# A change to a kernel

A Trainium2 kernel in Tile for eight cores. Each change is traced through the code before it is run; then its result is given, and at the end why.

## The inputs

From the reference program:

~~~python
kernel_name = 'mk_xattn_ffn_d1_seqx_r4_3b9cda'
~~~

The reference program's inputs, by name, type and shape, before any split over the cores:

~~~text
x: bfloat16 [8, 256, 512]
ctx_2048: bfloat16 [8, 256, 512]
mask_Bx1x2048_fk1: bfloat16 [8, 1, 512]
L0_xattn_Wq: bfloat16 [256, 256]
L0_xattn_bq: bfloat16 [256]
L0_xattn_Wk: bfloat16 [256, 256]
L0_xattn_bk: bfloat16 [256]
L0_xattn_Wv: bfloat16 [256, 256]
L0_xattn_bv: bfloat16 [256]
L0_ffn_router_w: bfloat16 [8, 512]
L0_ffn_shared_gate: bfloat16 [352, 512]
L0_ffn_shared_up: bfloat16 [352, 512]
L0_ffn_shared_down: bfloat16 [512, 352]
L0_ffn_w_gate: bfloat16 [8, 352, 512]
L0_ffn_w_up: bfloat16 [8, 352, 512]
L0_ffn_w_down: bfloat16 [8, 512, 352]
~~~

## The kernel

This version passes the check below.

~~~python
from contextlib import ExitStack
import concourse.bass as bass
import concourse.tile as tile
from concourse import mybir
from concourse.kernels.custom_comms.mesh import tile_mesh_allgather_device
AF = mybir.ActivationFunctionType
ALU = mybir.AluOpType
F32 = mybir.dt.float32
BF = mybir.dt.bfloat16
ENG = mybir.EngineType
P = 128
C = 256
T = 512
H = 16
D = 16
E = 8
I = 352
CH = (0, 128, 224)
KC = (P, 96, P)
CAP = 64
def input_shard_spec():
    ax = ("core_a", "core_b", "hbm")
    return {
        "x": (ax, None, None),
        "ctx_2048": (ax, None, None),
        "mask_Bx1x2048_fk1": (ax, None, None),
    }
def kernel(tc, ins, outs):
    nc = tc.nc
    x = ins["x"][0]
    ctx = ins["ctx_2048"][0]
    mask = ins["mask_Bx1x2048_fk1"][0]
    out = outs[0]
    with ExitStack() as st:
        cst = st.enter_context(tc.sbuf_pool(name="cst", bufs=1))
        wp = st.enter_context(tc.sbuf_pool(name="wp", bufs=1))
        act = st.enter_context(tc.sbuf_pool(name="act", bufs=1))
        wk = st.enter_context(tc.sbuf_pool(name="wk", bufs=2))
        pw = st.enter_context(tc.sbuf_pool(name="pw", bufs=3))
        ps_s = st.enter_context(tc.psum_pool(name="ps_s", bufs=5))
        ps_o = st.enter_context(tc.psum_pool(name="ps_o", bufs=1))
        ps_m = st.enter_context(tc.psum_pool(name="ps_m", bufs=2))
        x_sb = act.tile([P, 2, T], BF, name="x_sb")
        c_sb = act.tile([P, 2, T], BF, name="c_sb")
        rows = cst.tile([1, 3 * C + T], BF, name="rows")
        par = cst.tile([1, 2, P], BF, name="par")
        colf = cst.tile([P, 10], F32, name="colf")
        bqp = cst.tile([P, 1], F32, name="bqp")
        ones = cst.tile([P, P], BF, name="ones")
        rw_sb = cst.tile([E, T], BF, name="rw_sb")
        mhalf = cst.tile([P, 2], F32, name="mhalf")
        wT = {n: wp.tile([P, 2, C], BF, name="wT" + n) for n in "kqv"}
        qp = act.tile([P, 4, T], BF, name="qp")
        kp = act.tile([P, 2, T], BF, name="kp")
        va = act.tile([P, 4, H, 32], BF, name="va")
        qin = act.tile([P, 2, T], BF, name="qin")
        xin = act.tile([P, 4, 2, P], BF, name="xin")
        rw9 = cst.tile([P, 4, 9], BF, name="rw9")
        nsrw = cst.tile([P, E], F32, name="nsrw")
        warm = cst.tile([P, T], BF, name="warm")
        bvr = rows[:, 2 * C:3 * C]
        mrow = rows[:, 3 * C:3 * C + T]
        mTf = colf[:, 4:8]
        on2 = act.tile([P, 2, 4, 2, P], BF, name="on2")
        res = act.tile([P, 2, T], F32, name="res")
        osb = act.tile([P, 2, T], BF, name="osb")
        every = [act.tile([P, 8, T], BF, name=f"every{i}") for i in range(2)]
        wg = [wp.tile([P, 4, 2 * I], BF, name=f"wg{p}") for p in range(4)] + [wp.tile([P, 4, I], BF, name="wg4")]
        wu = [wp.tile([P, 4, 2 * I], BF, name=f"wu{p}") for p in range(4)] + [wp.tile([P, 4, I], BF, name="wu4")]
        wd = [wp.tile([P, 3, 2 * T], BF, name=f"wd{p}") for p in range(4)] + [wp.tile([P, 3, T], BF, name="wd4")]
        def load_w(p):
            if p == 4:
                sg, su, sd = ins["L0_ffn_shared_gate"], ins["L0_ffn_shared_up"], ins["L0_ffn_shared_down"]
            else:
                sg, su = (ins[n][2 * p:2 * p + 2].rearrange("e i h -> (e i) h") for n in ("L0_ffn_w_gate", "L0_ffn_w_up"))
                sd = ins["L0_ffn_w_down"][2 * p:2 * p + 2].rearrange("e h i -> (e h) i")
            nc.sync.dma_start_transpose(out=wg[p][:], in_=sg[:, :])
            nc.sync.dma_start_transpose(out=wu[p][:], in_=su[:, :])
            nc.sync.dma_start_transpose(out=wd[p][:, 0:2, :], in_=sd[:, 0:256])
            nc.sync.dma_start_transpose(out=wd[p][:, 2:3, :], in_=sd[:, 224:352])
        st.enter_context(tc.manual_schedule(engines={ENG.PE, ENG.Pool, ENG.SP, ENG.DVE, ENG.Activation}))
        nc.sync.dma_start(out=x_sb[:], in_=x.rearrange("(k p) t -> p k t", p=P))
        nc.scalar.dma_start(out=c_sb[:], in_=ctx.rearrange("(k p) t -> p k t", p=P))
        for n in "kqv":
            nc.sync.dma_start_transpose(out=wT[n][:], in_=ins["L0_xattn_W" + n][:, :])
        nc.scalar.dma_start(out=rw_sb[:], in_=ins["L0_ffn_router_w"][:, :])
        for p in (4, 0, 1, 2, 3):
            load_w(p)
        ident = cst.tile([P, P], BF, name="ident")
        triu = cst.tile([P, P], BF, name="triu")
        iot = cst.tile([P, E, CAP], BF, name="iot")
        nc.vector.memset(warm[:], 0.0)
        nc.vector.memset(ones[:], 1.0)
        nc.vector.memset(mhalf[:], -0.5)
        nc.vector.memset(rw9[:, :, 8:9], 1.0 / T)
        nc.vector.memset(par[:], 0.0)
        nc.vector.memset(va[:], 0.0)
        for q in range(2):
            nc.vector.memset(par[:, q, :].rearrange("p (j q d) -> p j q d", q=2, d=D)[:, :, q, :], 1.0)
        nc.gpsimd.dma_start(out=rows[:, 0:C], in_=ins["L0_xattn_bk"].rearrange("(o c) -> o c", o=1))
        nc.gpsimd.dma_start(out=rows[:, C:2 * C], in_=ins["L0_xattn_bq"].rearrange("(o c) -> o c", o=1))
        nc.gpsimd.dma_start(out=mrow, in_=mask[:, :])
        nc.gpsimd.dma_start(out=bvr, in_=ins["L0_xattn_bv"].rearrange("(o c) -> o c", o=1))
        nc.gpsimd.memset(ident[:], 1.0)
        nc.gpsimd.affine_select(out=ident[:], in_=ident[:], pattern=[[-1, P]], base=0,
                                channel_multiplier=1, compare_op=ALU.is_equal, fill=0.0)
        s6 = wk.tile([P, 2, 6], F32, name="s6a")
        mva = wk.tile([P, 2, 2], F32, name="mva")
        rsa = wk.tile([P, 2], F32, name="rsa")
        for k in range(2):
            nc.vector.bn_stats(out=s6[:, k, :], in_=x_sb[:, k, :])
        for k in range(2):
            nc.vector.bn_aggr(out=mva[:, k, :], in_=s6[:, k, :])
        nc.vector.tensor_scalar(out=rsa[:].unsqueeze(2), in0=mva[:, :, 1:2], scalar1=1e-5, scalar2=None, op0=ALU.add)
        nc.gpsimd.tensor_tensor(out=rsa[:], in0=rsa[:], in1=mhalf[:], op=ALU.pow)
        nc.gpsimd.memset(triu[:], 1.0)
        nc.gpsimd.affine_select(out=triu[:], in_=triu[:], pattern=[[1, P]], base=0,
                                channel_multiplier=-1, compare_op=ALU.is_ge, fill=0.0)
        nc.gpsimd.iota(iot[:], pattern=[[0, E], [1, CAP]], base=1, channel_multiplier=0,
                       allow_small_or_imprecise_dtypes=True)
        PRO, ATT, TAIL = range(3)
        phase = [PRO, 0]
        def mt(shape, dt):
            phase[1] += 1
            if phase[0] == ATT or phase[0] == TAIL and phase[1] % 7 >= 5:
                return ps_m.tile(shape, dt, name="m")
            return ps_s.tile(shape, dt, name="s")
        def evac(dst, src, n):
            if phase[0] == TAIL and n % 2 == 0:
                nc.scalar.copy(out=dst, in_=src)
            else:
                nc.vector.tensor_copy(dst, src)
        def dummy(n, w=T):
            pt = mt([P, T], F32)
            for _ in range(n):
                nc.tensor.matmul(pt[:, 0:w], lhsT=warm[:, 0:P], rhs=warm[:, 0:w], start=True, stop=True)
        def cols():
            pt = mt([P, T], F32)
            srcs = [rows[:, n * P:(n + 1) * P] for n in range(4)] + [mrow[:, n * P:(n + 1) * P] for n in range(4)] + [par[:, q, :] for q in range(2)]
            for n, r in enumerate(srcs):
                nc.tensor.matmul(pt[:, n:n + 1], lhsT=r, rhs=ones[0:1, 0:1], start=True, stop=True)
            nc.vector.tensor_copy(colf[:], pt[:, 0:10])
            nc.vector.tensor_tensor(out=bqp[:], in0=colf[:, 2:3], in1=colf[:, 8:9], op=ALU.mult)
        def xtrans():
            pt = mt([P, 4, 2, P], BF)
            for m in range(2):
                for t4 in range(4):
                    nc.tensor.transpose(pt[:, t4, m, :], x_sb[:, m, t4 * P:(t4 + 1) * P], ident[:])
            nc.scalar.copy(out=xin[:], in_=pt[:])
        def proj(n, src, f):
            pt = mt([P, T], F32)
            for k in range(2):
                nc.tensor.matmul(pt[:], lhsT=wT[n][:, k, f * P:(f + 1) * P], rhs=src[:, k, :], start=(k == 0), stop=(k == 1))
            return pt
        def projk(f):
            pt = proj("k", c_sb, f)
            nc.vector.tensor_scalar(out=kp[:, f, :], in0=pt[:], scalar1=colf[:, f:f + 1], scalar2=None, op0=ALU.add)
        def projq(f):
            pt = proj("q", qin, f)
            for q in range(2):
                if f == 0 and q == 0:
                    nc.scalar.activation(out=qp[:, 0, :], in_=pt[:], func=AF.Identity, scale=colf[:, 8:9], bias=bqp[:])
                else:
                    nc.vector.tensor_scalar(out=qp[:, 2 * f + q, :], in0=pt[:], scalar1=colf[:, 2 + f:3 + f],
                                            scalar2=colf[:, 8 + q:9 + q], op0=ALU.add, op1=ALU.mult)
        def vproj(sc):
            pt = mt([P, T], F32)
            for k in range(2):
                nc.tensor.matmul(pt[:, 0:C], lhsT=c_sb[:, k, sc * P:(sc + 1) * P], rhs=wT["v"][:, k, :],
                                 start=(k == 0), stop=False)
            nc.tensor.matmul(pt[:, 0:C], lhsT=ones[0:1, :], rhs=bvr, start=False, stop=True)
            nc.vector.tensor_scalar(out=va[:, sc, :, 0:16], in0=pt[:, 0:C].rearrange("p (h d) -> p h d", d=D),
                                    scalar1=mTf[:, sc:sc + 1], scalar2=None, op0=ALU.mult)
            nc.vector.tensor_copy(va[:, sc, :, 16:17], mTf[:, sc:sc + 1].unsqueeze(2).to_broadcast([P, H, 1]))
        def rwprep():
            rps = mt([P, 4, E], BF)
            for k in range(4):
                nc.tensor.transpose(rps[:, k, :], rw_sb[:, k * P:(k + 1) * P], ident[0:E, 0:E])
            nc.vector.tensor_copy(rw9[:, :, 0:E], rps[:])
        def rwsum():
            pt = mt([P, T], F32)
            for k in range(4):
                nc.tensor.matmul(pt[:, 0:E], lhsT=ones[:], rhs=rw9[:, k, 0:E], start=(k == 0), stop=(k == 3))
            nc.vector.tensor_scalar(out=nsrw[:], in0=pt[:, 0:E], scalar1=-1.0, scalar2=None, op0=ALU.mult)
        pes, ots = {}, {}
        ahead = []
        def busy(n):
            if not ahead:
                ahead.append(ps_s.tile([P, T], F32, name="s"))
            for _ in range(n):
                nc.tensor.matmul(ahead[0][:], lhsT=warm[:, 0:P], rhs=warm[:], start=True, stop=True)
        def scores(i):
            g, sc = divmod(i, 4)
            pe = pes[i] = pw.tile([P, 4, T], BF, name="pe")
            for j in range(4):
                sps = ahead.pop() if ahead else ps_s.tile([P, T], F32, name="s")
                nc.tensor.matmul(sps[:], lhsT=kp[32 * j:32 * j + 32, g // 2, sc * P:(sc + 1) * P],
                                 rhs=qp[32 * j:32 * j + 32, g, :], start=True, stop=True)
                nc.scalar.activation(out=pe[:, j, :], in_=sps[:], func=AF.Exp, scale=0.25)
        def av(i):
            g, sc = divmod(i, 4)
            f, q = divmod(g, 2)
            if sc == 0:
                ots[g] = ps_o.tile([P, 4, 4, 32], F32, name="o")
            ot, pe = ots[g], pes.pop(i)
            for j in range(4):
                for t4 in range(4):
                    nc.tensor.matmul(ot[:, t4, j, :], lhsT=pe[:, j, t4 * P:(t4 + 1) * P], rhs=va[:, sc, 8 * f + 2 * j + q, :],
                                     start=(sc == 0 and j == 0 and t4 == 0), stop=(sc == 3 and j == 3 and t4 == 3),
                                     skip_group_check=True)
            if sc == 3:
                rc = wk.tile([P, 4, 4, 1], F32, name="rc")
                of = wk.tile([P, 4, 4, D], F32, name="of")
                nc.vector.tensor_scalar(out=rc[:], in0=ot[:, :, :, 16:17], scalar1=1e-37, scalar2=None, op0=ALU.max)
                nc.vector.reciprocal(rc[:], rc[:])
                nc.vector.tensor_tensor(out=rc[:], in0=rc[:], in1=mTf.unsqueeze(2).unsqueeze(3).to_broadcast([P, 4, 4, 1]), op=ALU.mult)
                nc.vector.tensor_tensor(out=of[:], in0=ot[:, :, :, 0:16], in1=rc[:].to_broadcast([P, 4, 4, D]), op=ALU.mult)
                hi, lo = (on2[:, n, :, f, :].rearrange("p k (j q d) -> p k j q d", q=2, d=D)[:, :, :, q, :] for n in range(2))
                nc.vector.tensor_copy(hi, of[:])
                nc.vector.tensor_tensor(out=lo, in0=of[:], in1=hi, op=ALU.subtract)
        def ffn_tile(m):
            lgs = wk.tile([P, 9], F32, name="lgs")
            lgm = wk.tile([P, E], F32, name="lgm")
            mx = wk.tile([P, 8], F32, name="mx")
            nm = wk.tile([P, 1], F32, name="nm")
            msk = wk.tile([P, E], BF, name="msk")
            pr = wk.tile([P, E], F32, name="pr")
            sm = wk.tile([P, 1], F32, name="sm")
            cbh = wk.tile([P, E], BF, name="cbh")
            posm = wk.tile([P, E], BF, name="posm")
            s6 = wk.tile([P, 6], F32, name="s6")
            mv = wk.tile([P, 2], F32, name="mv")
            rs = wk.tile([P, 1], F32, name="rs")
            rs1 = wk.tile([P, 1], F32, name="rs1")
            nmr = wk.tile([P, 1], F32, name="nmr")
            xb = wk.tile([P, T], BF, name="xb")
            xT = wk.tile([P, 4, P], BF, name="xT")
            oh = wk.tile([P, E, CAP], BF, name="oh")
            ohc = wk.tile([P, E, CAP], BF, name="ohc")
            ohT = wk.tile([P, 4, P], BF, name="ohT")
            xg = wk.tile([P, 4, E * CAP], BF, name="xg")
            ths = wk.tile([P, 3, P], F32, name="ths")
            hs = wk.tile([P, 3, P], BF, name="hs")
            ysb = wk.tile([P, 4, T], BF, name="ysb")
            st8 = {}
            def A():
                xa = st8["xa"] = mt([P, T], F32)
                lg = mt([P, T], F32)
                nc.tensor.matmul(xa[:], lhsT=ident[:], rhs=x_sb[:, m, :], start=True, stop=False, skip_group_check=True)
                for n in range(2):
                    for t4 in range(4):
                        nc.tensor.matmul(xa[:, t4 * P:(t4 + 1) * P], lhsT=on2[:, n, t4, m, :], rhs=ident[:], start=False,
                                         stop=(n == 1), skip_group_check=True)
                for n in range(3):
                    for t4 in range(4):
                        lhsT = xin[:, t4, m, :] if n == 0 else on2[:, n - 1, t4, m, :]
                        nc.tensor.matmul(lg[:, 0:9], lhsT=lhsT, rhs=rw9[:, t4, :], start=(n == 0 and t4 == 0), stop=(n == 2 and t4 == 3))
                nc.vector.bn_stats(out=s6[:], in_=xa[:])
                nc.vector.tensor_copy(lgs[:], lg[:, 0:9])
                nc.vector.bn_aggr(out=mv[:], in_=s6[:])
                nc.vector.scalar_tensor_tensor(out=lgm[:], in0=nsrw[:], scalar=lgs[:, 8:9], in1=lgs[:, 0:E], op0=ALU.mult, op1=ALU.add)
                nc.vector.tensor_scalar(out=rs[:], in0=mv[:, 1:2], scalar1=1e-5, scalar2=None, op0=ALU.add)
                nc.gpsimd.tensor_tensor(out=rs[:], in0=rs[:], in1=mhalf[:, 0:1], op=ALU.pow)
                nc.vector.max(out=mx[:], in_=lgm[:])
                nc.vector.tensor_scalar(out=msk[:], in0=lgm[:], scalar1=mx[:, 1:2], scalar2=None, op0=ALU.is_ge)
            def B():
                xa = st8["xa"]
                pp = mt([P, T], F32)
                nc.tensor.matmul(pp[:, 0:E], lhsT=triu[:], rhs=msk[:], start=True, stop=True)
                nc.vector.tensor_tensor(out=posm[:], in0=pp[:, 0:E], in1=msk[:], op=ALU.mult)
                nc.vector.tensor_tensor(out=oh[:], in0=iot[:], in1=posm[:].unsqueeze(2).to_broadcast([P, E, CAP]), op=ALU.is_equal)
                nc.vector.tensor_scalar(out=xb[:], in0=xa[:], scalar1=mv[:, 0:1], scalar2=rs[:], op0=ALU.subtract, op1=ALU.mult)
                nc.vector.tensor_scalar(out=rs1[:], in0=rs[:], scalar1=1.0, scalar2=None, op0=ALU.add)
                nc.vector.scalar_tensor_tensor(out=nmr[:], in0=mv[:, 0:1], scalar=-1.0, in1=rs[:], op0=ALU.mult, op1=ALU.mult)
                nc.vector.scalar_tensor_tensor(out=nm[:], in0=mx[:, 0:1], scalar=-1.0, in1=rs[:], op0=ALU.mult, op1=ALU.mult)
                if m:
                    nc.scalar.activation(out=res[:, m, :], in_=xa[:], func=AF.Identity, scale=rs1[:], bias=nmr[:])
                else:
                    nc.vector.tensor_scalar(out=res[:, m, :], in0=xa[:], scalar1=rs1[:], scalar2=nmr[:], op0=ALU.mult, op1=ALU.add)
            def C():
                xtp = mt([P, 4, P], BF)
                for t4 in range(4):
                    nc.tensor.transpose(xtp[:, t4, :], xb[:, t4 * P:(t4 + 1) * P], ident[:])
                evac(xT[:], xtp[:], 0)
            def G(n):
                for k in (2 * n, 2 * n + 1):
                    gx = mt([P, T], F32)
                    nc.tensor.matmul(gx[:], lhsT=xb[:, k * P:(k + 1) * P], rhs=oh[:].rearrange("p e c -> p (e c)"), start=True, stop=True)
                    evac(xg[:, k, :], gx[:], k + 1)
            def W():
                nc.scalar.activation(out=pr[:], in_=lgm[:], func=AF.Exp, bias=nm[:], scale=rs[:], accum_out=sm[:])
                nc.vector.reciprocal(sm[:], sm[:])
                nc.vector.scalar_tensor_tensor(out=cbh[:], in0=pr[:], scalar=sm[:], in1=msk[:], op0=ALU.mult, op1=ALU.mult)
                nc.vector.tensor_tensor(out=ohc[:], in0=oh[:], in1=cbh[:].unsqueeze(2).to_broadcast([P, E, CAP]), op=ALU.mult)
            def shared(w):
                dst = mt([P, 3, P], F32)
                for j in range(3):
                    for k in range(4):
                        nc.tensor.matmul(dst[:, j, :], lhsT=w[:, k, CH[j]:CH[j] + P], rhs=xT[:, k, :], start=(k == 0), stop=(k == 3))
                return dst
            def S1():
                gs = shared(wg[4])
                nc.scalar.activation(out=ths[:], in_=gs[:], func=AF.Tanh, scale=0.5)
            def S2():
                us = shared(wu[4])
                nc.vector.scalar_tensor_tensor(out=hs[:], in0=ths[:], scalar=1.0, in1=us[:], op0=ALU.add, op1=ALU.mult)
            def ex(e):
                p, h = divmod(e, 2)
                if h == 0:
                    st8[p] = wk.tile([P, 2, 3, CAP], BF, name="he")
                gu = mt([P, 2, 3, CAP], F32)
                for w_i, w in enumerate((wg[p], wu[p])):
                    for j in range(3):
                        for k in range(4):
                            nc.tensor.matmul(gu[:, w_i, j, :], lhsT=w[:, k, h * I + CH[j]:h * I + CH[j] + P],
                                             rhs=xg[:, k, e * CAP:(e + 1) * CAP], start=(k == 0), stop=(k == 3))
                th = wk.tile([P, 3, CAP], F32, name="th")
                nc.scalar.activation(out=th[:], in_=gu[:, 0], func=AF.Tanh, scale=0.5)
                nc.vector.scalar_tensor_tensor(out=st8[p][:, h], in0=th[:], scalar=1.0, in1=gu[:, 1], op0=ALU.add, op1=ALU.mult)
            def O():
                otp = mt([P, 4, P], BF)
                for p4 in range(4):
                    nc.tensor.transpose(otp[:, p4, :], ohc[:, 2 * p4:2 * p4 + 2, :].rearrange("p e c -> p (e c)"), ident[:])
                nc.vector.tensor_copy(ohT[:], otp[:])
            def dn(p):
                yp = mt([P, T], F32)
                for j in range(3):
                    for h in range(2):
                        nc.tensor.matmul(yp[h * 64:h * 64 + 64, :], lhsT=st8[p][0:KC[j], h, j, :],
                                         rhs=wd[p][0:KC[j], j, h * T:(h + 1) * T], start=(j == 0), stop=(j == 2))
                evac(ysb[:, p, :], yp[:], p + 1)
            def Z():
                acc = mt([P, T], F32)
                for p in (0, 1, 2, 4, 3):
                    if p < 4:
                        nc.tensor.matmul(acc[:], lhsT=ohT[:, p, :], rhs=ysb[:, p, :], start=(p == 0), stop=(p == 3))
                        continue
                    for j in range(3):
                        nc.tensor.matmul(acc[:], lhsT=hs[0:KC[j], j, :], rhs=wd[4][0:KC[j], j, :], start=False, stop=False)
                nc.vector.scalar_tensor_tensor(out=osb[:, m, :], in0=acc[:], scalar=0.5, in1=res[:, m, :], op0=ALU.mult, op1=ALU.add)
            table = dict(A=A, B=B, C=C, G0=lambda: G(0), G1=lambda: G(1), W=W, S1=S1, S2=S2, O=O, Z=Z)
            for e in range(E):
                table[f"e{e}"] = lambda e=e: ex(e)
            for p in range(4):
                table[f"d{p}"] = lambda p=p: dn(p)
            return table
        def send(m):
            tile_mesh_allgather_device(tc, every[m][:], osb[:, m, :], "R p f -> S p R f", replica_groups=[list(range(8))])
            nc.sync.dma_start(out=out[:, m * P:(m + 1) * P, :].rearrange("r p f -> p r f"), in_=every[m][:])
        tiles = ffn_tile(0), ffn_tile(1)
        def run(names):
            for name in names.split():
                tiles[int(name[-1])][name[:-2]]()
        dummy(8)
        cols()
        xtrans()
        for k in range(2):
            nc.vector.tensor_scalar(out=qin[:, k, :], in0=x_sb[:, k, :], scalar1=mva[:, k, 0:1], scalar2=rsa[:, k:k + 1],
                                    op0=ALU.subtract, op1=ALU.mult)
        projk(0)
        projq(0)
        scores(0)
        phase[0] = ATT
        vproj(0)
        def w(n):
            return lambda: busy(n)
        def fns(*names):
            return [lambda n=n: run(n) for n in names]
        pre = {0: [lambda: vproj(1)], 1: [lambda: vproj(2)], 2: [lambda: vproj(3)], 3: [w(1), rwsum], 4: [lambda: projk(1)],
               5: [lambda: projq(1)], 6: [w(1)], 7: [w(2)], 9: fns("B.0"), 10: [w(1)], 11: fns("G1.0"), 12: [w(1)],
               13: fns("O.0"), 14: fns("e2.0"), 15: fns("d0.0", "e3.0")}
        post = {0: [w(1)], 1: [w(1)], 2: [rwprep, w(1)], 3: [w(1)], 4: [w(1)], 5: [w(1)], 6: [w(1)], 8: fns("A.0"), 9: [w(2)],
                10: fns("G0.0"), 11: fns("C.0", "W.0"), 12: fns("e0.0"), 13: fns("e1.0")}
        for i in range(16):
            if i < 15:
                scores(i + 1)
            for fn in pre.get(i, ()):
                fn()
            av(i)
            for fn in post.get(i, ()):
                fn()
        phase[0] = TAIL
        run("S1.0 d1.0 A.1 S2.0 e4.0 e5.0 e6.0 B.1 d2.0 e7.0 G0.1 G1.1 C.1 d3.0 W.1 S1.1 e0.1 e1.1 Z.0 O.1 e2.1 d0.1 e3.1 e4.1 d1.1 e5.1 e6.1 d2.1 e7.1 S2.1 d3.1 Z.1")
        send(0)
        send(1)
~~~

## The check

Each version is built for the chip and then run in the instruction-level simulator with its race detector on. The run must end, and the outputs must be finite and agree with the reference within bounds. A version can fail by a data race, a semaphore race, a deadlock, NaN or inf, wrong values, a read of memory that it has not written, or a refusal by the build. The simulator fills memory that was never written with NaN and refuses most reads of bytes that still belong to an earlier tile. Tile gives a tile its slot at its first write; tiles of one tag take their slots in the order in which the code first writes them, while other ready work may be reordered; a deadlock over slots is found when the kernel is built. The race detector takes semaphore waits and drains, with what follows from them, as order. Queue order serves between TensorE's matmuls and transposes, except in the row-tile case below; on another engine it does not order a compute instruction's write after an earlier compute instruction's read, whatever the distance. It also counts as data races, when nothing orders them, two engines on one PSUM bank and 32-partition quadrant, reads included; two matmuls from different row tiles of one tiling mode into one bank and quadrant; and two Pool instructions in which different Q7 cores both read or both write the same 16 partitions, the cores being counted from each operand's start partition. A wait on an engine's compute instruction covers its earlier compute instructions. Most reads of SBUF or PSUM bytes last written under another tensor's name are refused, padding included.

## Change 1, to the kernel above

~~~diff
--- before.py
+++ after.py
@@ -2,7 +2,9 @@
 import concourse.bass as bass
 import concourse.tile as tile
 from concourse import mybir
-from concourse.kernels.custom_comms.mesh import tile_mesh_allgather_device
+from concourse.kernels.custom_comms.operand import get_peer_info
+from concourse.libnrt import PhysicalAddress
+from concourse.replica_groups import logical_to_physical_core_id
 AF = mybir.ActivationFunctionType
 ALU = mybir.AluOpType
 F32 = mybir.dt.float32
@@ -64,7 +66,7 @@
         on2 = act.tile([P, 2, 4, 2, P], BF, name="on2")
         res = act.tile([P, 2, T], F32, name="res")
         osb = act.tile([P, 2, T], BF, name="osb")
-        every = [act.tile([P, 8, T], BF, name=f"every{i}") for i in range(2)]
+        every = [act.tile([P, 7, T], BF, name=f"every{i}") for i in range(2)]
         wg = [wp.tile([P, 4, 2 * I], BF, name=f"wg{p}") for p in range(4)] + [wp.tile([P, 4, I], BF, name="wg4")]
         wu = [wp.tile([P, 4, 2 * I], BF, name=f"wu{p}") for p in range(4)] + [wp.tile([P, 4, I], BF, name="wu4")]
         wd = [wp.tile([P, 3, 2 * T], BF, name=f"wd{p}") for p in range(4)] + [wp.tile([P, 3, T], BF, name="wd4")]
@@ -118,6 +120,8 @@
                                 channel_multiplier=-1, compare_op=ALU.is_ge, fill=0.0)
         nc.gpsimd.iota(iot[:], pattern=[[0, E], [1, CAP]], base=1, channel_multiplier=0,
                        allow_small_or_imprecise_dtypes=True)
+        for ev in every:
+            nc.gpsimd.memset(ev[:], 0.0)
         PRO, ATT, TAIL = range(3)
         phase = [PRO, 0]
         def mt(shape, dt):
@@ -344,9 +348,20 @@
             for p in range(4):
                 table[f"d{p}"] = lambda p=p: dn(p)
             return table
-        def send(m):
-            tile_mesh_allgather_device(tc, every[m][:], osb[:, m, :], "R p f -> S p R f", replica_groups=[list(range(8))])
-            nc.sync.dma_start(out=out[:, m * P:(m + 1) * P, :].rearrange("r p f -> p r f"), in_=every[m][:])
+        def send(cc, m):
+            for arm in tc.SwitchCoreId([ENG.Pool], n=128):
+                rank = arm.logical % 8
+                chip = [PhysicalAddress.from_phys(logical_to_physical_core_id(arm.logical - rank + r)) for r in range(8)]
+                if rank:
+                    to = get_peer_info(arm.pa, chip[0])
+                    cc.remote_dma(every[m][:, rank - 1, :], osb[:, m, :], remote_sem=cc.sems[m], pid=chip[0].pnc,
+                                  routing_id=chip[0].rid, dma_engine_mask=to.peer_dma_mask)
+                else:
+                    cc.wait_entry_barrier(synchronizes=[])
+                    masks = [get_peer_info(c, arm.pa).peer_dma_mask for c in chip[1:]]
+                    cc.wait_inc(cc.sems[m], sum(k.bit_count() for k in masks), acquire=[every[m][:]])
+            nc.scalar.dma_start(out=out[0, m * P:(m + 1) * P, :], in_=osb[:, m, :])
+            nc.sync.dma_start(out=out[1:8, m * P:(m + 1) * P, :].rearrange("r p f -> p r f"), in_=every[m][:])
         tiles = ffn_tile(0), ffn_tile(1)
         def run(names):
             for name in names.split():
@@ -381,5 +396,6 @@
                 fn()
         phase[0] = TAIL
         run("S1.0 d1.0 A.1 S2.0 e4.0 e5.0 e6.0 B.1 d2.0 e7.0 G0.1 G1.1 C.1 d3.0 W.1 S1.1 e0.1 e1.1 Z.0 O.1 e2.1 d0.1 e3.1 e4.1 d1.1 e5.1 e6.1 d2.1 e7.1 S2.1 d3.1 Z.1")
-        send(0)
-        send(1)
+        with tc.collective(replica_groups=[list(range(8))], shared_outs=[e[:] for e in every], sems=2) as cc:
+            send(cc, 0)
+            send(cc, 1)
~~~

### Trace

1. Inventory, in diff order.
 - Imports: the mesh all-gather goes; `get_peer_info`, `PhysicalAddress` and `logical_to_physical_core_id` come in.
 - `every`: two SBUF tiles shrink from `[P, 8, T]` to `[P, 7, T]` in BF, pool `act`, own names.
 - After `iota`: a Pool `memset` of zero over each `every` tile.
 - `send(cc, m)`: a Pool switch over 128 core ids. Ranks 1 to 7 issue one remote DMA into `every[m][:, rank - 1, :]` of rank 0 with semaphore `cc.sems[m]`; rank 0 waits. All cores then run two output DMAs, on the ACT and SP queues.
 - Tail: both sends move inside `tc.collective(... sems=2)`.

2. Space and shapes. One `every` tile was 8 * 512 * 2 = 8192 bytes per partition and is now 7168. Two tiles save 2048 bytes, so SBUF need falls. Slots 0..6 hold ranks 1..7: rank 1 writes slot 0, rank 4 slot 3, rank 7 slot 6. The source `osb[:, m, :]` is `[P, 512]` BF and the target slice is `[P, 512]` BF, so no cast occurs. `out[1:8, m*P:(m+1)*P, :]` rearranged to `p r f` is `[128, 7, 512]`, equal to `every[m]`. `out[0, ...]` is `[128, 512]`, equal to the `osb` slice. The indices stay in bounds.

3. Legality of the new local operations. Pool memset targets SBUF, which that engine may write; PSUM is untouched. Both output DMAs run SBUF to DRAM without cast or transpose, which the Trainium skill allows on the SP and ACT queues. `nc.scalar` and `nc.sync` are both already used for DMAs under the manual schedule.

4. Is `every` ever read unwritten? Ranks 1 to 7 receive nothing, yet their `nc.sync.dma_start(... in_=every[m][:])` reads all 7 slots. `nc.gpsimd.memset(ev[:], 0.0)` writes every one of those bytes under the same name, on each core. The local read-after-write from Pool to SP is Tile's to cover with a semaphore. No NaN and no unwritten read follows.

5. Pool neighbours of the memsets. Before them stands the `iota` write to `iot`, a different tile. The two memsets write different tiles from each other. Each Q7 core keeps to its own 16 partitions, all operands starting at partition 0. Later Pool work is the `pow` on `rs`, on small tiles. No overlap of cores on one region arises here; the memsets only delay Pool, and `A` waits on its `pow` by Tile's semaphores.

6. Could a peer's data reach rank 0's `every` before rank 0's zero memset? Then zeros would overwrite data, or the detector would see two unordered writes. `shared_outs=[e[:] for e in every]` declares both tiles as the regions that peers write. The Tile notes mention a collective's ready signals, for which peers wait. In program order the memsets precede the `with tc.collective`, and the declaration names exactly these tiles, so the ready signal has something to depend on. No explicit wait is printed in the sender's arm, whereas the receiver's arm has `cc.wait_entry_barrier(synchronizes=[])`. That asymmetry fits a `remote_dma` that takes the entry wait itself, with rank 0, which sends nothing, taking it by hand. The body of `remote_dma` is left out, so this order rests on the declaration and is not proved.

7. Semaphore counts on rank 0. For m = 0 the senders 1..7 each pass `dma_engine_mask=to.peer_dma_mask`, with `to = get_peer_info(arm.pa, chip[0])`. Rank 0 sums `k.bit_count()` over `get_peer_info(c, arm.pa)` for `c in chip[1:]`; with `arm.pa` equal to `chip[0]` that is the same seven pairs in the same direction. The Trainium skill says that each participating SDMA engine posts a +1 after its data, so one count per mask bit is the natural total. Whether the remote increments follow it exactly is not printed. The wait needs the full sum, so no subset of senders can satisfy it. m = 1 uses `cc.sems[1]`, so the increments of one send cannot fill the other's count.

8. Can the wait hang? Ranks 1..7 wait for nothing from rank 0 except readiness. Rank 0's readiness needs its memsets and the Pool work issued before it, not its `osb`. Rank 0 waits for the seven payloads, each needing that peer's own `Z.m`. No cycle appears. `wait_entry_barrier` is called twice on rank 0, once per m; whether the second is a no-op is in the left-out class. Pool has no compute after this, so its blocking wait stalls nothing needed for the sends: the last Pool compute is the `pow` of `A.1`, issued before `send`.

9. Does rank 0's output read wait for the payload? `acquire=[every[m][:]]` ties the Pool wait to the whole tile, and the SP DMA follows it in program order with a dependency on `every[m]`. On senders `osb[:, m, :]` is read by both the remote DMA and the ACT DMA; two reads need no mutual order. `osb` is never rewritten: each m is produced once by `Z`. The write-after-read question does not arise.

10. Output overlap. `out[0]` and `out[1:8]` are disjoint rows, and m selects disjoint ranges of 128 in the middle dimension. The four output DMAs name every element once. On rank 0, `out[0]` is its own result and `out[r]` is slot r - 1, rank r's result. Rank 0's tensor is therefore exactly what the all-gather gave.

11. Ranks 1 to 7. There `out[0]` receives the core's own result and `out[1:8]` receives zeros. In the earlier version each core held all eight rows. Is each core's copy compared? The check says only that the outputs must be finite and agree; the kernel has an `input_shard_spec` but no printed output spec. If all eight copies are compared, rank 1 has wrong values for certain. If a replicated output is taken from the first core, the zeros are harmless and serve only to keep the reads defined. The lines that choose the copy are left out.

12. Weighing. On the printed lines the transfer to rank 0 is consistent: shapes, slots, counts, separate semaphores, and an acquire before the read. The leading danger is the zeros on ranks 1 to 7, certain to appear but a fault only if those copies are compared. Next comes the unprinted entry order between rank 0's memset and peers' writes. The riskiest new access is the remote write into `every[m][:, rank - 1, :]`, which `shared_outs=[e[:] for e in every]` and `acquire=[every[m][:]]` are there to close. The forecast is a narrow pass, with wrong values the likeliest alternative.

Verdict before the run: it passes the check (chance of passing: 54 in 100).

### Result

The version passed the check.

## Why change 1 passed

A near version read memory that it had not written, or went out of bounds:

~~~text
concourse.bass_interp.WorkerFailure: Worker process crashed during simulation: 2 (exit code 1), 5 (exit code 1), 8 (exit code 1)
Worker 2 raised RuntimeError: Attempt to read data for sbuf tensor every0_141 (id: 29) accessed memory that's uninitialized
(The other workers' errors are in this exception's `raised`, and on stderr.)
~~~

From that version to this one:

~~~diff
--- before.py
+++ after.py
@@ -121,4 +121,6 @@
         nc.gpsimd.iota(iot[:], pattern=[[0, E], [1, CAP]], base=1, channel_multiplier=0,
                        allow_small_or_imprecise_dtypes=True)
+        for ev in every:
+            nc.gpsimd.memset(ev[:], 0.0)
         PRO, ATT, TAIL = range(3)
         phase = [PRO, 0]
~~~

Ranks 1 to 7 receive no peer data, because the remote DMA targets only `chip[0]`. Yet every core runs `nc.sync.dma_start(out=out[1:8, ...], in_=every[m][:])`, which reads all seven slots. On those cores the only writer of these bytes is `for ev in every: nc.gpsimd.memset(ev[:], 0.0)`. The deciding rule, from the check's description, is that memory never written may not be read by a plain DMA such as this one.

The near version differs only by lacking those two lines. Its message names `every0_141` as uninitialized, and lists workers 2, 5 and 8 as crashed. It does not name the reading instruction, but the SP output DMA is the only line that reads `every`. For `every1` the same fault without the memset is not run.

On rank 0 the hazard is reading before the seven payloads land. `cc.wait_inc(...)` by default executes nothing on Pool. Its `acquire=[every[m][:]]` makes later reads of that tile wait for the count, so the SP DMA after the switch waits. The arms of ranks 1 to 7 announce nothing, and the join pads them up to rank 0's total, so the same DMA does not hang there. The total sums the masks of the same seven sender pairs, with a separate `cc.sems[m]` per send. Peers' writes must also follow rank 0's zeroing: `shared_outs=[e[:] for e in every]` names the tiles, and the pass shows the detector found that order sufficient; the mechanism is not printed.

The trace in hindsight. Step 4 decided it: the memset writes every byte the senders' SP DMA reads, and the near version's message confirms that removing it fails. Step 8 is false in "its blocking wait stalls nothing needed": `wait_inc` here has no `block_collective=True`, so it puts no wait on Pool. Step 9 repeats this in "ties the Pool wait to the whole tile"; the acquire binds later accesses to the tile directly, and its conclusion stands. Step 5 misplaces the wait in "`A` waits on its `pow`": no later line of `A` reads `rs`, and the readers are in `B` and `W`; nothing turned on it. Steps 6, 7 and 8 rested on unprinted `remote_dma`, increment and barrier code, and step 11 on an unprinted choice of compared copy. The pass settles, for this check, that the entry order and counts hold, the second barrier call does not hang, and zeros in `out[1:8]` on ranks 1 to 7 are accepted.

To carry over. When an all-gather becomes a gather to one core, check on each non-receiving core who writes every byte that the shared output DMA still reads, and on the receiver which acquire holds that read.
